# A change to a kernel

A Trainium2 kernel in raw Bass. Each change is traced through the code before it is run; then its result is given, and at the end why.

## The inputs

From the reference program:

~~~python
kernel_name = 'mk_flamingo_gated_d2_seqx_r8_5703f4'
~~~

The reference program's inputs, by name, type and shape:

~~~text
x: float32 [2, 512, 128]
ctx_768: float32 [2, 154, 96]
mask_BxS2_bk0: bool [2, 154]
g_xattn: float32 [2]
g_ffn: float32 [2]
L0_xattn_ln_x_g: float32 [96]
L0_xattn_ln_x_b: float32 [96]
L0_xattn_ln_l_g: float32 [128]
L0_xattn_ln_l_b: float32 [128]
L0_xattn_qn_g: float32 [64]
L0_xattn_kn_g: float32 [64]
L0_xattn_Wq: float32 [128, 128]
L0_xattn_Wkv: float32 [256, 96]
L0_xattn_Wlkv: float32 [256, 128]
L0_xattn_Wo: float32 [128, 128]
L0_xattn_bo: float32 [128]
L0_ffn_Wr: float32 [128, 8]
L0_ffn_Wg: float32 [8, 128, 512]
L0_ffn_Wu: float32 [8, 128, 512]
L0_ffn_Wd: float32 [8, 512, 128]
L1_xattn_wq: float32 [128, 128]
L1_xattn_bq: float32 [128]
L1_xattn_wk: float32 [96, 128]
L1_xattn_bk: float32 [128]
L1_xattn_wv: float32 [96, 128]
L1_xattn_bv: float32 [128]
L1_xattn_wo: float32 [128, 128]
L1_xattn_bo: float32 [128]
L1_ffn_Ws1: float32 [128, 512]
L1_ffn_bs1: float32 [512]
L1_ffn_Ws2: float32 [256, 128]
L1_ffn_bs2: float32 [128]
L1_ffn_We1: float32 [12, 128, 768]
L1_ffn_be1: float32 [12, 768]
L1_ffn_We2: float32 [12, 384, 128]
L1_ffn_be2: float32 [12, 128]
L1_ffn_Wr: float32 [128, 12]
L1_ffn_br: float32 [12]
~~~

## The kernel

This version passes the check below. Parts that the changes do not touch are left out, as marked.

~~~python
import math
from contextlib import ExitStack
import concourse.bass as bass
from concourse import mybir
from concourse.alu_op_type import AluOpType as ALU
ACT = mybir.ActivationFunctionType
AX = mybir.AxisListType
F32 = mybir.dt.float32
F32R = mybir.dt.float32r
U8 = mybir.dt.uint8
I32 = mybir.dt.int32
P = 128
B, S, D = 2, 512, 128
T = B * S // P
TB = S // P
N = B * S
CK, DC = 154, 96
# ... lines 18 to 21 left out
E0, E1 = 8, 12
LN_EPS = 1e-5
RMS_EPS2 = 1e-16
TAU = 1.5
DEPTH_SCALE = 1.0 / 12 ** 0.5
BIG = 1e30
LO = 16
BANKS = 8
COLS = 512
class Layer:
    def __init__(self, experts, blocks, function, shared_blocks):
        self.experts, self.blocks, self.function = experts, blocks, function
        self.shared_blocks = shared_blocks
# ... lines 35 to 40 stand in the diff
            return 4 + r // self.shared_blocks, r % self.shared_blocks, self.shared_blocks
        return s // self.blocks, s % self.blocks, self.blocks
    def last_steps(self):
        return self.steps + 2 * self.shared_blocks
def flamingo(nc, A, out):
    with ExitStack() as ctx:
        def sb(name, shape, dt=F32):
            return ctx.enter_context(nc.sbuf_tensor(name, shape, dt))
        def sem(name):
            return ctx.enter_context(nc.semaphore(name))
        xres = sb("xres", [P, T, D])
        z = sb("z", [P, T, D])
        zT = sb("zT", [P, N])
# ... lines 54 to 71 left out
        tg = sb("tg", [P, 4])
# ... lines 73 to 78 left out
        br = sb("br", [P, E1])
# ... lines 80 to 92 left out
        be2 = sb("be2", [P, P])
# ... lines 94 to 106 left out
        k_a = sb("k_a", [P, 5120], F32R)
        k_b = sb("k_b", [P, 1024], F32R)
        v_a = sb("v_a", [P, 4352])
# ... lines 110 to 115 stand in the diff
        comb_w = sb("comb_w", [P, T, 13])
        biases = sb("biases", [P, 2, 6])
        selp = sb("selp", [P, 2, P], F32R)
        selpk = sb("selpk", [P, P], F32R)
        raw = sb("raw", [P, 2, 1536])
        wh = sb("wh", [P, 2, 1536], F32R)
        wl = sb("wl", [P, 2, 1536], F32R)
        zh, zl = q_s[:, 0:N], q_s[:, N:2 * N]
        free = qkv[:, :, :].rearrange("p t c -> p (t c)")
        hh = q_s[:, 2 * N:3 * N].rearrange("p (a n) -> p a n", a=2)
        hl = q_s[:, 3 * N:4 * N].rearrange("p (a n) -> p a n", a=2)
        act_out = free[:, 0:N].rearrange("p (a n) -> p a n", a=2)
        yT = free[:, 2 * N:3 * N]
        oT = zT
        cbs = probs[:, 0:2, :]
        ytmp = probs[:, 2:4, :]
        rcp = z[0:64, TB:T, :].rearrange("p t d -> p (t d)")
        ps = ctx.enter_context(nc.psum_tensor("ps", [P, BANKS, COLS], F32))
        dve_link, act_link, pool_link = sem("dve_link"), sem("act_link"), sem("pool_link")
        x_in, ctx_in, w0_in, vec_in, w1_in = (sem(n) for n in ("x_in", "ctx_in", "w0_in", "vec_in", "w1_in"))
        const_ready, zeroed = sem("const_ready"), sem("zeroed")
        var_ready, rstd_ready, z_ready, zT_psum, zT_ready = (
            sem(n) for n in ("var_ready", "rstd_ready", "z_ready", "zT_psum", "zT_ready"))
        gate_ready = sem("gate_ready")
        wT_psum, wT_ready, cT_psum, cT_ready, cz_ready = (
            sem(n) for n in ("wT_psum", "wT_ready", "cT_psum", "cT_ready", "cz_ready"))
        proj_psum, proj_used, cproj_psum, cproj_used = (
            sem(n) for n in ("proj_psum", "proj_used", "cproj_psum", "cproj_used"))
        ss_ready, rn_ready = sem("ss_ready"), sem("rn_ready")
        staged, turn_psum, turned_a, turned_v = (sem(n) for n in ("staged", "turn_psum", "turned_a", "turned_v"))
        kv_ready = sem("kv_ready")
        mx_psum, mx_used, zh_ready, zl_ready = (sem(n) for n in ("mx_psum", "mx_used", "zh_ready", "zl_ready"))
        q1_psum, kv1_psum, k1_staged, k1_psum, k1_ready, v1_ready, q1_staged, q1_turned = (
# ... lines 149 to 155 stand in the diff
        route_psum, gap_ready, e_ready, comb_staged, comb_psum, comb_ready = (
            sem(n) for n in ("route_psum", "gap_ready", "e_ready", "comb_staged", "comb_psum", "comb_ready"))
        y_turned, y_added, out_done = sem("y_turned"), sem("y_added"), sem("out_done")
        ffn_sem = [{n: sem(f"{n}_{i}") for n in (
            "w_in_a", "w_in_b", "w_high", "up_split", "w_split", "g_ready", "u_ready", "act_ready", "hid_ready", "hh_ready",
            "hl_ready", "down_done", "y_used", "y_summed", "c_ready", "c_copied")} for i in range(2)]
        HEAD_START = {"hid_ready": 1, "hl_ready": 2, "down_done": 2, "y_used": 2, "c_copied": 2}
        LAYERS = [Layer(E0, 4, ACT.Silu, 0), Layer(E1, 3, ACT.Gelu, 2)]
        def bcast(ap, *shape):
            return ap.broadcast_to(list(shape))
        def linked(eng, link):
            count = [0]
            def do(ins, wait=True):
                count[0] += 1
                ins.then_inc(link, 1)
                if wait:
                    eng.wait_ge(link, count[0])
# ... lines 173 to 188 left out
        OWN = (5, 7)
        KEYS1, PROJECT0, TURN0, ROUTE0 = 3, 14, 17, 19
        PROJECT1, TURN1, ROUTE1 = 26, 33, 37
        LEAD = 3
        block = ctx.enter_context(nc.Block())
        @block.sync
        def _(sp):
            x_rows = A["x"].rearrange("b (t p) d -> p (b t) d", p=P)
            sp.dma_start(xres[:, :, :], x_rows).then_inc(x_in, 16)
# ... lines 198 to 200 left out
            for dst, src in (
# ... lines 202 to 205 left out
                sp.dma_start(dst, src).then_inc(w0_in, 16)
# ... lines 207 to 224 left out
            def expert_loads(layer, e, b):
                into = ffn_sem[layer][("w_in_a", "w_in_b")[b]]
                w = LAYERS[layer].blocks * P
                if layer == 0:
# ... lines 229 to 232 left out
                    down = A["L0_ffn_Wd"][e, :, :]
                else:
                    sp.dma_start(raw[:, b, 0:2 * w], A["L1_ffn_We1"][e, :, :].rearrange("a p n -> p (a n)")).then_inc(into, 32)
                    down = A["L1_ffn_We2"][e, :, :]
# ... lines 237 to 265 left out
            sp.wait_ge(ffn_sem[0]["w_split"], E0)
            first_loads(1)
            later_loads(1)
            sp.wait_ge(ffn_sem[1]["w_split"], E1 - 1)
# ... lines 270 to 278 left out
        def turned_to0(i):
            if i < 4:
                part, packed = divmod(i, 2)
# ... lines 282 to 285 left out
            part, h = divmod(r - 2, 2)
            return k_a0[:, part, b, h, P:5 * P].rearrange("p (a k) -> p a k", a=4)
        def turned_from0(i, a):
            if i < 4:
                part, packed = divmod(i, 2)
# ... lines 291 to 295 left out
            part, h = divmod(r - 2, 2)
# ... lines 297 to 319 left out
        def _(pool):
# ... lines 321 to 345 left out
            for m in range(2):
                tiles = slice(TB * m, TB * m + TB)
# ... lines 348 to 369 left out
            def ffn(layer, between):
                L, q = LAYERS[layer], ffn_sem[layer]
                def split_up(e, k, b, blocks):
# ... lines 373 to 376 left out
                    if layer == 1:
                        cols = slice(6 * e, 6 * e + 2 * blocks) if isinstance(e, int) else bass.ds(6 * e, 6)
# ... lines 379 to 382 left out
                def split_down(e, b, blocks):
                    cols = slice(2 * blocks * P, 3 * blocks * P)
# ... lines 385 to 389 left out
                    pool.tensor_tensor(wl[:, b, cols], raw[:, b, cols], wh[:, b, cols].bitcast(F32),
                                       ALU.subtract).then_inc(q["w_split"], 1)
                def add_y(m, n):
                    pool.wait_ge(q["y_used"], m + 3)
                    pool.wait_ge(q["y_summed"], m + 1)
                    part = yT[:, n * COLS:(n + 1) * COLS]
                    pool.tensor_tensor(part, part, ytmp[:, n, :], ALU.add).then_inc(q["y_summed"], 1)
                if layer == 1:
                    pool.wait_ge(beT_ready, 1)
                    pool.wait_ge(ffn_sem[0]["down_done"], LAYERS[0].pairs * LAYERS[0].steps + 2)
# ... lines 400 to 403 left out
                with pool.Fori(0, L.pairs - 1) as k:
                    for b in range(2):
                        used = L.steps * k + (b + 1) * 2 * L.blocks
                        pool.wait_ge(q["hid_ready"], used + 1)
# ... lines 408 to 410 left out
                        pool.wait_ge(q["down_done"], used + 2)
                        split_down(2 * k + 2 + b, b, L.blocks)
                k = L.pairs - 1
                for b in range(2):
                    used = L.steps * k + (b + 1) * 2 * L.blocks
                    if b == 0 and L.shared_blocks:
                        pool.wait_ge(q["hid_ready"], used + 1)
# ... lines 418 to 420 left out
                    if b == 0 and L.shared_blocks:
                        pool.wait_ge(q["down_done"], used + 2)
# ... lines 423 to 426 left out
            def gap_exponential(count):
                pool.wait_ge(gap_ready, count)
                pool.tensor_tensor(small[:, 15, 0:T], euler[:, :], small[:, 15, 0:T], ALU.pow).then_inc(e_ready, 1)
            def before_layer0():
# ... lines 431 to 436 left out
                pool.sem_inc(ffn_sem[0]["y_summed"], 2)
# ... lines 438 to 443 left out
                    last = pool.memset(v_a1[:, b, :, :].rearrange("p a (r s) -> p a r s", s=136)[:, :, :, 64:72], 1.0)
                last.then_inc(zeroed, 1)
            def before_layer1():
# ... lines 447 to 453 stand in the diff
            power(9, rstd[:, TB:T], half[:, 0:TB])
            ffn(1, before_layer1)
        @block.scalar
        def _(act):
            def copy(dst, src):
                return act.activation(dst, src, ACT.Copy)
            def gate(layer, k, s, last):
                L, q = LAYERS[layer], ffn_sem[layer]
                u, j, blocks = L.place(s, last)
                g = L.steps * k + s
                act.wait_ge(q["g_ready"], g + 1)
                act.wait_ge(q["hid_ready"], max(g, 1) if isinstance(g, int) else g)
                bias = 0.0
                if layer == 1:
                    act.wait_ge(q["up_split"], 2 * k + u // 2 + 1)
                    bias = biases[:, (u // 2) % 2, blocks + j:blocks + j + 1]
                act.activation(act_out[:, s % 2, :], ps[:, s % 2, :], L.function, bias=bias)\
                    .then_inc(q["act_ready"], 1)
# ... lines 472 to 499 stand in the diff
                        between[u]()
                    act.wait_ge(scores_ready, base + u + 1)
                    if u >= 4:
# ... lines 503 to 505 left out
            def turned_tokens(index, m, bank, parts):
                act.wait_ge(zT_psum, 2 * index + m + 1)
                cols = slice(m * COLS, (m + 1) * COLS)
                copy(zT[:, cols], ps[:, bank, :]).then_inc(zT_ready, 1)
                if parts:
                    copy(zh[:, cols], ps[:, bank, :]).then_inc(zh_ready, 1)
# ... lines 512 to 518 stand in the diff
            copy(wcat[:, :], ps[:, 2, 0:3 * P])
            copy(wkvT[:, :], ps[0:DC, 3, 0:2 * P])
            copy(woT[:, :], ps[:, 3, 2 * P:3 * P]).then_inc(wT_ready, 1)
# ... lines 522 to 524 left out
            act.activation(cT[:, 0:2, :], ps[0:DC, 4, 0:2 * P].rearrange("p (b k) -> p b k", b=B), ACT.Identity,
                           scale=gain, bias=shift)
            copy(rT[:, 0:2, :], ps[0:DC, 5, 0:2 * P].rearrange("p (b k) -> p b k", b=B))
            for b in range(B):
                left = slice(2 * P + 32 * b, 2 * P + 32 * b + KR)
                for j in range(H0):
                    act.activation(cT[:, 2 + b, 64 * j:64 * j + KR], ps[0:DC, 4, left], ACT.Identity,
                                   scale=gain, bias=shift)
# ... lines 533 to 535 left out
            for m in range(2):
                act.wait_ge(zT_psum, m + 1)
                act.activation(zT[:, m * COLS:(m + 1) * COLS], ps[:, m, :], ACT.Identity,
                               scale=colv[:, 0:1], bias=colv[:, 1:2]).then_inc(zT_ready, 1)
# ... lines 540 to 543 left out
            for t in range(T):
                act.wait_ge(proj_psum, t + 1)
                copy(qkv[:, t, :], ps[:, t % 4, 0:3 * P]).then_inc(proj_used, 1)
# ... lines 547 to 559 left out
            for i in range(16):
# ... lines 561 to 563 left out
                copy(turned_to0(i), turned_bank0(i)).then_inc(turned_a, 1)
            for m in range(2):
                act.wait_ge(shift_psum, m + 1)
                copy(combT[:, m * COLS:(m + 1) * COLS], ps[:, m, :]).then_inc(shift_ready, 1)
# ... lines 568 to 575 left out
            for i in range(4):
                act.wait_ge(k1_psum, i + 1)
                bank = ps[:, 5 + i % 2, :].rearrange("p (g k) -> p g k", g=G1)
                if i >= 2:
                    copy(k_b1[:, i - 2, :, :], bank).then_inc(k1_ready, 1)
                    continue
                for j in range(4):
# ... lines 583 to 589 stand in the diff
            copy(beT[:, :], ps[:, 7, 0:76]).then_inc(beT_ready, 1)
            act.wait_ge(zeroed, 11)
            for b in range(B):
                copy(v_a1[:, b, :, :].rearrange("p a (r s) -> p a r s", s=136)[:, :, :, 0:8],
# ... lines 594 to 611 left out
                    queries(q1_full, t - 2)
            act.wait_ge(q1_full_psum, T)
            queries(q1_full, T - 1)
# ... lines 615 to 625 stand in the diff
            def turn(dst, src, rows=P):
                return pe.transpose(dst, src, ident[0:rows, 0:rows])
            def up(layer, k, s, last):
                L, q = LAYERS[layer], ffn_sem[layer]
                u, j, blocks = L.place(s, last)
                g = L.steps * k + s
# ... lines 632 to 634 left out
                if not isinstance(g, int) or g >= 2:
                    pe.wait_ge(q["act_ready"], g - 1)
                    pe.wait_ge(q["hl_ready"], g - 1)
                cols = slice(n * COLS, (n + 1) * COLS)
                for bank, at, done in ((s % 2, layer, "g_ready"), (2 + s % 4, 1 - layer, "u_ready")):
                    w = slice((at * blocks + j) * P, (at * blocks + j + 1) * P)
                    pe.matmul(ps[:, bank, :], wl[:, b, w], zh[:, cols], start=True, stop=False)
                    pe.matmul(ps[:, bank, :], wh[:, b, w], zl[:, cols], start=False, stop=False)
                    pe.matmul(ps[:, bank, :], wh[:, b, w], zh[:, cols], start=False, stop=True)\
                        .then_inc(q[done], 1)
            def turn_result(layer, m):
                q, units = ffn_sem[layer], 2 * LAYERS[layer].all_experts
                pe.wait_ge(q["y_summed"], units + m + 1)
# ... lines 648 to 692 stand in the diff
                    pe.wait_ge(z_ready, T * index + t + 1)
                    last = turn(ps[:, bank, t % TB * P:(t % TB + 1) * P], z[:, t, :])
# ... lines 695 to 709 left out
            def project_out(layer, m, w):
                pe.wait_ge(oT_ready, 4 * layer + 2 * m + 2)
                for t in range(TB * m, TB * m + TB):
                    last = pe.matmul(ps[:, OWN[m], t % TB * P:(t % TB + 1) * P], oT[:, t * P:(t + 1) * P], w,
                                     start=True, stop=True)
                last.then_inc(o_psum, 1)
            def turn_attended(layer, m):
                pe.wait_ge(res_ready, 2 * layer + m + 1)
# ... lines 718 to 731 stand in the diff
                pe.wait_ge(zh_ready, 2 * layer + m + 1)
                pe.wait_ge(zl_ready, 2 * layer + m + 1)
            def before_experts(layer):
                wait_parts(layer, 1)
                pe.wait_ge(comb_ready, 2 * layer + 2)
# ... lines 737 to 742 left out
            def turn_keys1(i):
                pe.wait_ge(k1_staged, 1)
                if i >= 2:
                    pe.wait_ge(k1_ready, i - 1)
# ... lines 747 to 757 left out
            turn(ps[:, 3, 2 * P:3 * P], wo0[:, :]).then_inc(wT_psum, 1)
# ... lines 759 to 831 left out
            attend(22, 0, scores0, values0,
                   {KEYS1: keys1, 11: lambda: pe.wait_ge(k1_staged, 1),
# ... lines 834 to 847 stand in the diff
            turn(ps[:, 7, 0:P], beR[:, :]).then_inc(beT_psum, 1)
            for m in range(2):
                turn_tokens(2, m, m)
                pe.wait_ge(zT_ready, 4 + m + 1)
                for t in range(TB * m, TB * m + TB):
                    last = pe.matmul(ps[:, 2 + m, t % TB * P:(t % TB + 1) * P], zT[:, t * P:(t + 1) * P],
                                     w1[:, 0, :], start=True, stop=True)
                last.then_inc(q1_psum, 1)
            pe.wait_ge(beT_ready, 1)
# ... lines 857 to 896 left out
            pe.wait_ge(v1_ready, 1)
            attend(40, 22, scores1, values1,
# ... lines 899 to 914 stand in the diff
            do = linked(dve, dve_link)
            def statistics(x, st, out_mv, parts):
                for i, (rows, m) in enumerate(parts):
                    do(dve.bn_stats(st[0:rows, m, :], x[0:rows, m, :]), i == len(parts) - 1)
                for i, (rows, m) in enumerate(parts):
                    do(dve.bn_aggr(out_mv[0:rows, m, :], st[0:rows, m, :]), i == len(parts) - 1)
            def variance(tiles, twice=False):
                statistics(xres, stats, mv, [(P, t) for t in tiles])
                part = slice(tiles[0], tiles[-1] + 1)
                var = mv[:, part, 1:2].rearrange("p t o -> p (t o)")
                a, c = (1 + LN_EPS, LN_EPS * LN_EPS) if twice else (1.0, LN_EPS)
                dve.tensor_scalar(rstd[:, part], var, a, c, ALU.mult, ALU.add).then_inc(var_ready, 1)
            def scale_tokens(tiles, count):
                dve.wait_ge(rstd_ready, count)
                for t in tiles:
                    dve.tensor_scalar(z[:, t, :], xres[:, t, :], mv[:, t, 0:1], rstd[:, t:t + 1],
                                      ALU.subtract, ALU.mult).then_inc(z_ready, 1)
# ... lines 932 to 937 left out
            def divide_by_sums(layer, b, i):
                dve.wait_ge(pv_done, (11 * b + (6, 11)[i], 22 + 20 * b + 10 * (i + 1))[layer])
                bank = ps[:, 4 + 2 * b + i, :]
                before = 4 * layer + 2 * b + i
                if before:
                    dve.wait_ge(oT_ready, before)
                do(dve.reciprocal(rcp, bank[64:P, :]))
                dve.tensor_tensor(oT[64 * i:64 * i + 64, b * COLS:(b + 1) * COLS], bank[0:64, :],
                                  rcp, ALU.mult).then_inc(oT_ready, 1)
            def add_attention(layer, m):
                dve.wait_ge(o_psum, 2 * layer + m + 1)
                part = xres[:, 4 * m:4 * m + 4, :].rearrange("p t d -> p (t d)")
                dve.scalar_tensor_tensor(out=part, in0=ps[:, OWN[m], :], scalar=tg[:, layer:layer + 1],
                                         in1=part, op0=ALU.mult, op1=ALU.add).then_inc(res_ready, 1)
                dve.wait_ge(res_ready, 2 * layer + m + 1)
            def low_tokens(layer, m):
                dve.wait_ge(zh_ready, 2 * layer + m + 1)
                cols = slice(m * COLS, (m + 1) * COLS)
                dve.tensor_tensor(zl[:, cols], ps[:, OWN[m], :], zh[:, cols].bitcast(F32), ALU.subtract)\
                    .then_inc(zl_ready, 1)
# ... lines 958 to 969 stand in the diff
                dve.tensor_tensor(part, part, ps[:, m, :], ALU.add).then_inc(y_added, 1)
                dve.wait_ge(y_added, 2 * layer + m + 1)
            def multiply(layer, k, s, last):
                bank = ps[:, 2 + s % 4, :]
                L, q = LAYERS[layer], ffn_sem[layer]
                u, j, blocks = L.place(s, last)
                g = L.steps * k + s
                dve.wait_ge(q["act_ready"], g + 1)
                dve.wait_ge(q["u_ready"], g + 1)
                if layer == 0:
                    ins = dve.tensor_tensor(bank, bank, act_out[:, s % 2, :], ALU.mult)
                else:
                    ins = dve.scalar_tensor_tensor(
# ... lines 983 to 1070 stand in the diff
                        weigh(k, u, s)
            do(dve.memset(crstd[:, :], 1.0))
            dve.wait_ge(ctx_in, 32)
            statistics(ctx_rows, cstats, cmv, [(P, 0), (P, 1), (KR, 2), (KR, 3)])
            do(dve.tensor_scalar(crstd[:, 0:2], cmv[:, 0:2, 1:2].rearrange("p a o -> p (a o)"), LN_EPS, None, ALU.add))
            dve.tensor_scalar(crstd[0:KR, 2:4], cmv[0:KR, 2:4, 1:2].rearrange("p a o -> p (a o)"), LN_EPS, None,
                              ALU.add).then_inc(var_ready, 1)
            dve.wait_ge(rstd_ready, 1)
            for m in range(4):
                rows = slice(0, P if m < 2 else KR)
                dve.tensor_scalar(ctx_z[rows, m, :], ctx_rows[rows, m, :], cmv[rows, m, 0:1], crstd[rows, m:m + 1],
                                  ALU.subtract, ALU.mult).then_inc(cz_ready, 1)
            dve.wait_ge(x_in, 16)
            variance(range(T), twice=True)
# ... lines 1085 to 1090 stand in the diff
            do(dve.tensor_scalar(gqk[:, :], gqk[:, :], HD0 ** -0.5, None, ALU.mult))
            dve.wait_ge(cproj_used, 2)
            ckeys = ckv[:, :, 0:P].rearrange("p m (h c) -> p m h c", h=H0)
            csq = stage[:, 0:4 * P].rearrange("p (m h c) -> p m h c", m=4, h=H0)
            do(dve.tensor_tensor(csq, ckeys, ckeys, ALU.mult))
            do(dve.tensor_reduce(css[:, :, :], csq, AX.X, ALU.add))
            dve.tensor_scalar(css[:, :, :], css[:, :, :], 1.0 / HD0, RMS_EPS2, ALU.mult, ALU.max).then_inc(var_ready, 1)
            qk = qkv[:, :, 0:2 * P].rearrange("p t (h c) -> p t h c", h=4)
            sq = stage[:, 0:2048].rearrange("p (t h c) -> p t h c", t=T, h=4)
            for m in range(2):
                tiles = slice(TB * m, TB * m + TB)
                dve.wait_ge(proj_used, TB * m + TB)
# ... lines 1103 to 1109 left out
            for rows, blocks, heads in ((slice(0, P), slice(0, 2), slice(0, 2)),
                                        (slice(0, 64), slice(2, 4), slice(0, 1)), (slice(64, P), slice(2, 4), slice(1, 2))):
                src = ckeys[rows, blocks, heads, :]
# ... lines 1113 to 1118 left out
            for m in range(2):
                tiles = slice(TB * m, TB * m + TB)
# ... lines 1121 to 1134 left out
                dve.tensor_tensor(q_lo.bitcast(F32R), qq, q_hi, ALU.subtract).then_inc(staged, 1)
# ... lines 1136 to 1145 left out
            for u in range(2 * T):
                t, h = divmod(u, 2)
                dve.wait_ge(mx_psum, u + 1)
                row = ps[:, 2 * (u % 4):2 * (u % 4) + 2, :].rearrange("p a n -> p (a n)")[:, 0:COLS + CK]
                dve.tensor_reduce(mx[:, t, h:h + 1], row, AX.X, ALU.max).then_inc(mx_used, 1)
            dve.wait_ge(mx_used, 2 * T)
            dve.wait_ge(zeroed, 1)
            dve.tensor_scalar(comb_st[:, :, 0:2].bitcast(F32R), mx[:, :, 0:H0],
                              -1.0, None, ALU.mult).then_inc(shift_staged, 1)
# ... lines 1155 to 1162 left out
            for rows, blocks, j in [(slice(0, P), slice(0, 2), None)] + \
                    [(slice(32 * j, 32 * j + 32), slice(2, 4), j) for j in range(4)]:
                heads = slice(0, H1) if j is None else slice(j, H1, 4)
                src = ckv[rows, blocks, 0:P].rearrange("p m (h d) -> p m h d", h=H1)[:, :, heads, :]
                dst = st_k1[rows, blocks, heads, :]
                do(dve.tensor_copy(dst[:, :, :, 0:8].bitcast(F32R), src))
                dve.tensor_copy(dst[:, :, :, 8:16].bitcast(F32R), src)
                dve.tensor_tensor(dst[:, :, :, 16:24].bitcast(F32R), src, dst[:, :, :, 0:8], ALU.subtract)
# ... lines 1171 to 1178 stand in the diff
            scale_tokens(range(0, TB), 8)
            variance(range(TB, T))
            scale_tokens(range(TB, T), 9)
            dve.wait_ge(zeroed, 9)
            for m in range(2):
                dve.wait_ge(q1_psum, m + 1)
                dst = qkv[:, 4 * m:4 * m + 4, 0:P]
# ... lines 1186 to 1188 left out
                src = dst.rearrange("p t (h d) -> p t h d", h=H1)
# ... lines 1190 to 1194 left out
            for t in range(T):
                for g in range(G1 + 1):
                    dve.wait_ge(mx1_psum, 5 * t + g + 1)
                    if g < G1:
                        dve.tensor_reduce(mx[:, t, 4 * g:4 * g + 4], ps[:, g, :].rearrange("p (j k) -> p j k", j=4),
                                          AX.X, ALU.max).then_inc(mx1_used, 1)
                    else:
                        dve.tensor_reduce(mx[:, t, H1:2 * H1], ps[:, 4 + t % 2, :].rearrange("p (h k) -> p h k", h=H1)
                                          [:, :, 0:KR], AX.X, ALU.max).then_inc(mx1_used, 1)
                dve.wait_ge(mx1_used, 5 * t + 5)
                do(dve.tensor_tensor(small[:, t % 2, 0:H1], mx[:, t, 0:H1], mx[:, t, H1:2 * H1], ALU.max))
# ... lines 1206 to 1213 stand in the diff
        "L0_xattn_ln_l_g", "L0_xattn_ln_l_b", "L0_xattn_qn_g", "L0_xattn_kn_g", "L0_xattn_Wq", "L0_xattn_Wkv",
        "L0_xattn_Wlkv", "L0_xattn_Wo", "L0_xattn_bo", "L0_ffn_Wr", "L0_ffn_Wg", "L0_ffn_Wu", "L0_ffn_Wd",
        "L1_xattn_wq", "L1_xattn_bq", "L1_xattn_wk", "L1_xattn_bk", "L1_xattn_wv", "L1_xattn_bv", "L1_xattn_wo",
# ... lines 1217 to 1232 left out
~~~

## The check

Each version is built for the chip and then run in the instruction-level simulator with its race detector on. The run must end, and the outputs must be finite and agree with the reference within bounds. A version can fail by a data race, a semaphore race, a deadlock, NaN or inf, wrong values, a read of memory that it has not written, or a refusal by the build. The simulator fills memory that was never written with NaN and refuses most reads of bytes that still belong to an earlier tile.

## Change 1, to the kernel above

~~~diff
--- before.py
+++ after.py
@@ -35,6 +35,7 @@
         self.pairs = experts // 2
         self.steps = 4 * blocks
         self.all_experts = experts + (1 if shared_blocks else 0)
+        self.first = blocks - 1
     def place(self, s, last):
         if last and s >= self.steps and self.shared_blocks:
             r = s - self.steps
@@ -110,6 +111,7 @@
         v_b = sb("v_b", [P, 1280])
         probs = sb("probs", [P, 4, COLS])
         mx = sb("mx", [P, T, 32])
+        top = sb("top", [P, T, 8])
         small = sb("small", [P, 16, T * 12])
         comb_st = sb("comb_st", [P, T, P])
         combT = sb("combT", [P, N], F32R)
@@ -149,7 +151,8 @@
             sem(n) for n in ("q1_psum", "kv1_psum", "k1_staged", "k1_psum", "k1_ready", "v1_ready", "q1_staged", "q1_turned"))
         q1_turn_psum, q1_full_psum, q1_full, mx1_psum, mx1_used, shift1_staged = (
             sem(n) for n in ("q1_turn_psum", "q1_full_psum", "q1_full", "mx1_psum", "mx1_used", "shift1_staged"))
-        beT_psum, beT_ready, yinit_psum, y_init = (sem(n) for n in ("beT_psum", "beT_ready", "yinit_psum", "y_init"))
+        beT_psum, beT_ready, bias_psum, bias_added, logits_ready = (
+            sem(n) for n in ("beT_psum", "beT_ready", "bias_psum", "bias_added", "logits_ready"))
         shift_staged, shift_psum, shift_ready = sem("shift_staged"), sem("shift_psum"), sem("shift_ready")
         scores_ready, probs_ready, pv_done = sem("scores_ready"), sem("probs_ready"), sem("pv_done")
         oT_ready, o_psum, res_ready = sem("oT_ready"), sem("o_psum"), sem("res_ready")
@@ -447,7 +450,7 @@
                 power(10, rstd[:, 0:TB], half[:, 0:TB])
                 power(11, rstd[:, TB:T], half[:, 0:TB])
                 gap_exponential(2)
-                pool.wait_ge(y_init, 2)
+                do(pool.memset(yT[:, :], 0.0))
                 pool.sem_inc(ffn_sem[1]["y_summed"], 2)
             ffn(0, before_layer0)
             power(8, rstd[:, 0:TB], half[:, 0:TB])
@@ -472,28 +475,38 @@
             def first_gates(layer):
                 for s in range(2):
                     gate(layer, 0, s, False)
+            def high(layer, k, s, last):
+                L, q = LAYERS[layer], ffn_sem[layer]
+                g = L.steps * k + s
+                act.wait_ge(q["hid_ready"], g + 2)
+                act.wait_ge(q["down_done"], g + 1)
+                copy(hh[:, s % 2, :], ps[:, 2 + s % 4, :]).then_inc(q["hh_ready"], 1)
+            def first_steps(layer, steps):
+                for s in steps:
+                    high(layer, 0, s, False)
+                    gate(layer, 0, s + 2, False)
             def ffn(layer):
                 L, q = LAYERS[layer], ffn_sem[layer]
-                def high(k, s, last):
-                    u, j, blocks = L.place(s, last)
-                    g = L.steps * k + s
-                    act.wait_ge(q["hid_ready"], g + 2)
-                    act.wait_ge(q["down_done"], g + 1)
-                    copy(hh[:, s % 2, :], ps[:, 2 + s % 4, :]).then_inc(q["hh_ready"], 1)
-                    if j == 0:
-                        m, n = 4 * k + u, u % 2
-                        act.wait_ge(q["c_ready"], m + 1)
-                        act.wait_ge(q["y_used"], m + 1)
-                        copy(cbs[:, n, :], ps[:, 6 + n, :]).then_inc(q["c_copied"], 1)
+                def combine_weights(k, u):
+                    m, n = 4 * k + u, u % 2
+                    act.wait_ge(q["c_ready"], m + 1)
+                    act.wait_ge(q["y_used"], m + 1)
+                    copy(cbs[:, n, :], ps[:, 7 - n, :]).then_inc(q["c_copied"], 1)
                 with act.Fori(0, L.pairs - 1) as k:
-                    for s in range(L.steps):
-                        high(k, s, False)
+                    for s in range(L.first, L.first + L.steps):
+                        high(layer, k, s, False)
+                        if s % L.blocks == 0:
+                            combine_weights(k, s // L.blocks - 1)
                         gate(layer, k, s + 2, False)
                 k = L.pairs - 1
-                for s in range(L.last_steps()):
-                    high(k, s, True)
+                for s in range(L.first, L.last_steps()):
+                    high(layer, k, s, True)
+                    u, j, _ = L.place(s, True)
+                    if j == 0:
+                        combine_weights(k, u - 1)
                     if s + 2 < L.last_steps():
                         gate(layer, k, s + 2, True)
+                combine_weights(k, u)
             def exponentials(units, base, bias_of, between):
                 for u in range(units):
                     if u in between:
@@ -512,7 +525,7 @@
             def combine_columns(count):
                 for m in range(2):
                     act.wait_ge(comb_psum, count + m + 1)
-                    copy(combT[:, m * COLS:(m + 1) * COLS], ps[:, OWN[m], :]).then_inc(comb_ready, 1)
+                    copy(combT[:, m * COLS:(m + 1) * COLS], ps[:, OWN[1], :]).then_inc(comb_ready, 1)
             act.wait_ge(vec_in, N_VEC)
             act.activation(tg[:, :], gates[:, :], ACT.Tanh).then_inc(gate_ready, 1)
             act.wait_ge(wT_psum, 1)
@@ -583,7 +596,9 @@
                     rows = slice(32 * j, 32 * j + 32)
                     last = copy(k_a1[rows, i, :, j, :], bank[rows, :, :])
                 last.then_inc(k1_ready, 1)
+            first_steps(0, (0, 1))
             turned_tokens(1, 1, OWN[1], True)
+            first_steps(0, (2,))
             combine_columns(0)
             ffn(0)
             act.wait_ge(beT_psum, 1)
@@ -615,11 +630,10 @@
             exponentials(40, 22, lambda u: pad1[:, :] if u % 5 == 4 else 0.0,
                          {TURN1 + 2: lambda: turned_tokens(3, 0, OWN[0], True)})
             first_gates(1)
+            first_steps(1, (0,))
             turned_tokens(3, 1, OWN[1], True)
+            first_steps(1, (1,))
             combine_columns(2)
-            for m in range(2):
-                act.wait_ge(yinit_psum, m + 1)
-                copy(yT[:, m * COLS:(m + 1) * COLS], ps[:, OWN[m], :]).then_inc(y_init, 1)
             ffn(1)
         @block.tensor
         def _(pe):
@@ -648,45 +662,56 @@
                 for t in range(TB):
                     last = turn(ps[:, m, t * P:(t + 1) * P], yT[:, (TB * m + t) * P:(TB * m + t + 1) * P])
                 last.then_inc(y_turned, 1)
-            def first_ups(layer):
-                for s in range(LEAD):
+            def down_biases():
+                for t in range(T):
+                    last = pe.matmul(ps[:, 2 + t // TB, t % TB * P:(t % TB + 1) * P],
+                                     combT[:, t * P:(t + 1) * P].bitcast(F32), be2[:, :], start=True, stop=True)
+                    if t % TB == TB - 1:
+                        last.then_inc(bias_psum, 1)
+            def down(layer, k, s, last):
+                L, q = LAYERS[layer], ffn_sem[layer]
+                u, j, blocks = L.place(s, last)
+                g = L.steps * k + s
+                m, b, n = 4 * k + u, (u // 2) % 2, u % 2
+                if j == 0:
+                    if n == 0:
+                        pe.wait_ge(q["w_split"], 2 * k + u // 2 + 1)
+                    pe.wait_ge(q["c_copied"], m + 2)
+                pe.wait_ge(q["hh_ready"], g + 1)
+                pe.wait_ge(q["hl_ready"], g + 3)
+                w = slice((2 * blocks + j) * P, (2 * blocks + j + 1) * P)
+                bank = ps[:, 6 + n, :]
+                pe.matmul(bank, wl[:, b, w], hh[:, s % 2, :], start=(j == 0), stop=False)
+                pe.matmul(bank, wh[:, b, w], hl[:, s % 2, :], start=False, stop=False)
+                pe.matmul(bank, wh[:, b, w], hh[:, s % 2, :], start=False, stop=(j == blocks - 1))\
+                    .then_inc(q["down_done"], 1)
+            def ups(layer, steps):
+                for s in steps:
                     up(layer, 0, s, False)
             def ffn(layer):
                 L, q = LAYERS[layer], ffn_sem[layer]
-                def spread(m, e, b, n):
-                    if n == 0:
-                        pe.wait_ge(q["w_split"], e + 1)
-                    pe.wait_ge(q["y_used"], m + 1)
-                    pe.matmul(ps[:, 6 + n, :], selp[:, b, :], combT[:, n * COLS:(n + 1) * COLS],
+                def spread(m, b, n):
+                    pe.wait_ge(q["y_used"], m + 2)
+                    pe.matmul(ps[:, 7 - n, :], selp[:, b, :], combT[:, n * COLS:(n + 1) * COLS],
                               start=True, stop=True).then_inc(q["c_ready"], 1)
-                def down(k, s, last):
+                def step(k, s, last):
                     u, j, blocks = L.place(s, last)
-                    g = L.steps * k + s
-                    m, b, n = 4 * k + u, (u // 2) % 2, u % 2
-                    if j == 0:
-                        pe.wait_ge(q["c_copied"], m + 3)
-                    pe.wait_ge(q["hh_ready"], g + 1)
-                    pe.wait_ge(q["hl_ready"], g + 3)
-                    w = slice((2 * blocks + j) * P, (2 * blocks + j + 1) * P)
-                    bank = ps[:, 6 + n, :]
-                    pe.matmul(bank, wl[:, b, w], hh[:, s % 2, :], start=(j == 0), stop=False)
-                    pe.matmul(bank, wh[:, b, w], hl[:, s % 2, :], start=False, stop=False)
-                    pe.matmul(bank, wh[:, b, w], hh[:, s % 2, :], start=False, stop=(j == blocks - 1))\
-                        .then_inc(q["down_done"], 1)
-                    if j == blocks - 1 and not (last and s + 1 == L.last_steps()):
-                        spread(m + 1, 2 * k + (u + 1) // 2, ((u + 1) // 2) % 2, (u + 1) % 2)
-                spread(0, 0, 0, 0)
+                    if j == blocks - 1:
+                        spread(4 * k + u, (u // 2) % 2, u % 2)
+                    down(layer, k, s, last)
                 with pe.Fori(0, L.pairs - 1) as k:
-                    for s in range(L.steps):
+                    for s in range(L.first, L.first + L.steps):
                         up(layer, k, s + LEAD, False)
-                        down(k, s, False)
-                k = L.pairs - 1
-                for s in range(L.last_steps()):
-                    if s + LEAD < L.last_steps():
+                        step(k, s, False)
+                k, total = L.pairs - 1, L.last_steps()
+                for s in range(L.first, total):
+                    if s + LEAD < total:
                         up(layer, k, s + LEAD, True)
-                    if s + 1 == L.last_steps():
+                    if s == total - 2 and layer == 1:
+                        down_biases()
+                    if s == total - 1:
                         turn_result(layer, 0)
-                    down(k, s, True)
+                    step(k, s, True)
                 turn_result(layer, 1)
             def turn_tokens(index, m, bank):
                 for t in range(TB * m, TB * m + TB):
@@ -718,14 +743,17 @@
                 turn_tokens(2 * layer + 1, m, OWN[m])
             def route(layer, m, w, experts):
                 pe.wait_ge(zT_ready, 4 * layer + 2 + m + 1)
+                pe.wait_ge(zl_ready, 2 * layer + m + 1)
                 for t in range(TB * m, TB * m + TB):
-                    last = pe.matmul(ps[:, OWN[m] - 1, t * 16:t * 16 + experts], zT[:, t * P:(t + 1) * P], w,
+                    last = pe.matmul(ps[:, OWN[m], t * 16:t * 16 + experts], zT[:, t * P:(t + 1) * P], w,
                                      start=True, stop=True)
                 last.then_inc(route_psum, 1)
             def turn_combine(layer):
                 pe.wait_ge(comb_staged, layer + 1)
                 for t in range(T):
-                    last = turn(ps[:, OWN[t // TB], t % TB * P:(t % TB + 1) * P], comb_st[:, t, :])
+                    if t == TB:
+                        pe.wait_ge(comb_ready, 2 * layer + 1)
+                    last = turn(ps[:, OWN[1], t % TB * P:(t % TB + 1) * P], comb_st[:, t, :])
                     if t % TB == TB - 1:
                         last.then_inc(comb_psum, 1)
             def wait_parts(layer, m):
@@ -834,14 +862,21 @@
                     PROJECT0: lambda: project_out(0, 0, woT[:, :]), TURN0: lambda: turn_attended(0, 0),
                     ROUTE0: lambda: route(0, 0, wr0[:, :], E0)})
             wait_parts(0, 0)
-            first_ups(0)
+            ups(0, range(LEAD))
+            pe.wait_ge(logits_ready, 1)
             turn_keys1(0)
             project_out(0, 1, woT[:, :])
             for i in range(1, 4):
                 turn_keys1(i)
+            pe.wait_ge(k1_ready, 4)
+            ups(0, (3,))
+            down(0, 0, 0, False)
             turn_attended(0, 1)
-            pe.wait_ge(k1_ready, 4)
+            down(0, 0, 1, False)
             route(0, 1, wr0[:, :], E0)
+            ups(0, (4,))
+            down(0, 0, 2, False)
+            ups(0, (5,))
             turn_combine(0)
             before_experts(0)
             ffn(0)
@@ -899,16 +934,16 @@
                    {PROJECT1: lambda: project_out(1, 0, w1[:, 1, :]), TURN1: lambda: turn_attended(1, 0),
                     ROUTE1: lambda: route(1, 0, wr1[:, :], E1)})
             wait_parts(1, 0)
-            first_ups(1)
+            ups(1, range(LEAD))
             project_out(1, 1, w1[:, 1, :])
+            down(1, 0, 0, False)
             turn_attended(1, 1)
+            down(1, 0, 1, False)
             route(1, 1, wr1[:, :], E1)
+            pe.wait_ge(logits_ready, 3)
+            ups(1, (3, 4))
             turn_combine(1)
             before_experts(1)
-            for m in range(2):
-                pe.matmul(ps[:, OWN[m], :], be2[:, :], combT[:, m * COLS:(m + 1) * COLS].bitcast(F32),
-                          start=True, stop=True).then_inc(yinit_psum, 1)
-            pe.wait_ge(y_init, 2)
             ffn(1)
         @block.vector
         def _(dve):
@@ -958,12 +993,21 @@
             def logits(layer, m, experts):
                 dve.wait_ge(route_psum, 2 * layer + m + 1)
                 tiles = slice(TB * m, TB * m + TB)
-                src = ps[:, OWN[m] - 1, 0:T * 16].rearrange("p (t e) -> p t e", t=T)[:, tiles, 0:experts]
+                src = ps[:, OWN[m], 0:T * 16].rearrange("p (t e) -> p t e", t=T)[:, tiles, 0:experts]
                 dst = small[:, 0, 0:T * experts].rearrange("p (t e) -> p t e", t=T)[:, tiles, :]
                 if layer == 0:
-                    do(dve.tensor_copy(dst, src))
+                    ins = dve.tensor_copy(dst, src)
                 else:
-                    do(dve.tensor_tensor(dst, src, br[:, :].unsqueeze(1).broadcast_to([P, TB, experts]), ALU.add))
+                    ins = dve.scalar_tensor_tensor(out=dst, in0=src, scalar=1.0 / TAU,
+                                                   in1=br[:, :].unsqueeze(1).broadcast_to([P, TB, experts]),
+                                                   op0=ALU.mult, op1=ALU.add)
+                ins.then_inc(logits_ready, 1)
+            def add_down_biases():
+                for m in range(2):
+                    dve.wait_ge(bias_psum, m + 1)
+                    part = xres[:, 4 * m:4 * m + 4, :].rearrange("p t d -> p (t d)")
+                    dve.tensor_tensor(part, part, ps[:, 2 + m, :], ALU.add).then_inc(bias_added, 1)
+                dve.wait_ge(bias_added, 2)
             def add_result(layer, m):
                 dve.wait_ge(y_turned, 2 * layer + m + 1)
                 part = xres[:, 4 * m:4 * m + 4, :].rearrange("p t d -> p (t d)")
@@ -983,88 +1027,100 @@
                         out=bank, in0=bank, scalar=biases[:, (u // 2) % 2, j:j + 1],
                         in1=act_out[:, s % 2, :], op0=ALU.add, op1=ALU.mult)
                 ins.then_inc(q["hid_ready"], 1)
+            def low(layer, k, s):
+                L, q = LAYERS[layer], ffn_sem[layer]
+                g = L.steps * k + s
+                dve.wait_ge(q["hid_ready"], g + 2)
+                dve.wait_ge(q["hh_ready"], g + 1)
+                dve.wait_ge(q["down_done"], g + 1)
+                dve.tensor_tensor(hl[:, s % 2, :], ps[:, 2 + s % 4, :], hh[:, s % 2, :].bitcast(F32),
+                                  ALU.subtract).then_inc(q["hl_ready"], 1)
             def attended(layer, experts, count):
+                def multiply0(s):
+                    multiply(layer, 0, s, False)
                 for i in range(2):
                     divide_by_sums(layer, 0, i)
                 add_attention(layer, 0)
                 variance(range(0, TB))
                 scale_tokens(range(0, TB), count)
+                divide_by_sums(layer, 1, 0)
+                low_tokens(layer, 0)
                 logits(layer, 0, experts)
-                low_tokens(layer, 0)
-                for i in range(2):
-                    divide_by_sums(layer, 1, i)
-                multiply(layer, 0, 0, False)
+                divide_by_sums(layer, 1, 1)
+                multiply0(0)
                 add_attention(layer, 1)
                 variance(range(TB, T))
-                multiply(layer, 0, 1, False)
+                multiply0(1)
+                low(layer, 0, 0)
                 scale_tokens(range(TB, T), count + 1)
+                multiply0(2)
+                low(layer, 0, 1)
                 low_tokens(layer, 1)
+                if layer == 0:
+                    multiply0(3)
                 logits(layer, 1, experts)
-            def choose(layer, experts):
+                choose(layer, experts, (lambda: low(0, 0, 2)) if layer == 0 else (lambda: multiply0(3)))
+                if layer == 0:
+                    multiply0(4)
+                low(layer, 0, LAYERS[layer].first)
+            def choose(layer, experts, meanwhile):
                 def v(i, n=experts):
                     return small[:, i, 0:T * n].rearrange("p (t e) -> p t e", t=T)
+                def over(x, n=experts):
+                    return x.unsqueeze(2).broadcast_to([P, T, n])
                 def row(i):
                     return small[:, i, 0:T]
-                def over(i, n=experts):
-                    return small[:, i, 0:T].unsqueeze(2).broadcast_to([P, T, n])
+                logit, first_hot, second_hot, hot, rest, weights = v(0), v(1), v(2), v(3), v(4), v(5)
                 first = rev[:, 0:experts].unsqueeze(1).broadcast_to([P, T, experts])
                 dve.wait_ge(const_ready, 7)
-                if layer == 1:
-                    do(dve.tensor_scalar(v(0), v(0), 1.0 / TAU, None, ALU.mult))
-                for i, source in ((0, 0), (1, 5)):
-                    do(dve.tensor_reduce(row(13 + i), v(source), AX.X, ALU.max))
-                    do(dve.tensor_tensor(v(3), v(source), over(13 + i), ALU.is_equal))
-                    do(dve.tensor_tensor(v(3), v(3), first, ALU.mult))
-                    do(dve.tensor_reduce(row(4), v(3), AX.X, ALU.max))
-                    do(dve.tensor_tensor(v(1 + i), v(3), over(4), ALU.is_equal))
+                dve.wait_ge(logits_ready, 2 * layer + 2)
+                for t in range(T):
+                    do(dve.max(top[:, t, :], logit[:, t, :]), t == T - 1)
+                dve.tensor_tensor(row(15), top[:, :, 1], top[:, :, 0], ALU.subtract).then_inc(gap_ready, 1)
+                for i, (source, chosen) in enumerate(((logit, first_hot), (rest, second_hot))):
+                    do(dve.tensor_tensor(hot, source, over(top[:, :, i]), ALU.is_equal))
+                    do(dve.tensor_tensor(hot, hot, first, ALU.mult))
+                    do(dve.tensor_reduce(row(14), hot, AX.X, ALU.max))
+                    do(dve.tensor_tensor(chosen, hot, over(row(14)), ALU.is_equal))
                     if i == 0:
-                        do(dve.scalar_tensor_tensor(out=v(5), in0=v(1), scalar=-BIG, in1=v(0), op0=ALU.mult, op1=ALU.add))
-                dve.tensor_tensor(row(15), row(14), row(13), ALU.subtract).then_inc(gap_ready, 1)
+                        do(dve.scalar_tensor_tensor(out=rest, in0=first_hot, scalar=-BIG, in1=logit,
+                                                    op0=ALU.mult, op1=ALU.add))
+                meanwhile()
                 dve.wait_ge(e_ready, layer + 1)
-                do(dve.tensor_scalar(row(6), row(15), 1.0, None, ALU.add))
-                do(dve.reciprocal(row(7), row(6)))
-                scale = DEPTH_SCALE if layer == 0 else 1.0
-                do(dve.tensor_scalar(row(7), row(7), tg[:, 2 + layer:3 + layer], scale, ALU.mult, ALU.mult))
-                do(dve.tensor_tensor(row(8), row(15), row(7), ALU.mult))
-                do(dve.tensor_tensor(v(9), v(1), over(7), ALU.mult))
-                do(dve.tensor_tensor(v(10), v(2), over(8), ALU.mult))
+                do(dve.tensor_scalar(row(12), row(15), 1.0, None, ALU.add), False)
+                do(dve.tensor_tensor(weights, second_hot, over(row(15)), ALU.mult))
+                do(dve.reciprocal(row(13), row(12)), False)
+                do(dve.tensor_tensor(weights, weights, first_hot, ALU.add))
+                for dst in (comb_w[:, :, 0:experts], comb_st[:, :, 0:experts].bitcast(F32R)):
+                    do(dve.scalar_tensor_tensor(out=dst, in0=over(row(13)), scalar=tg[:, 2 + layer:3 + layer],
+                                                in1=weights, op0=ALU.mult, op1=ALU.mult), dst is not comb_w)
                 cols = LAYERS[layer].all_experts
-                w = comb_w[:, :, 0:cols]
-                do(dve.tensor_tensor(comb_w[:, :, 0:experts], v(9), v(10), ALU.add))
-                if cols > experts:
-                    do(dve.tensor_copy(comb_w[:, :, experts:cols], tg[:, 3:4].unsqueeze(1).broadcast_to([P, T, 1])))
-                do(dve.tensor_copy(comb_st[:, :, 0:cols].bitcast(F32R), w))
-                dve.tensor_tensor(comb_st[:, :, LO:LO + cols].bitcast(F32R), w, comb_st[:, :, 0:cols], ALU.subtract)\
-                    .then_inc(comb_staged, 1)
+                dve.tensor_tensor(comb_st[:, :, LO:LO + cols].bitcast(F32R), comb_w[:, :, 0:cols], comb_st[:, :, 0:cols],
+                                  ALU.subtract).then_inc(comb_staged, 1)
             def ffn(layer):
                 L, q = LAYERS[layer], ffn_sem[layer]
-                def low(k, s):
-                    g = L.steps * k + s
-                    dve.wait_ge(q["hid_ready"], g + 2)
-                    dve.wait_ge(q["hh_ready"], g + 1)
-                    dve.wait_ge(q["down_done"], g + 1)
-                    dve.tensor_tensor(hl[:, s % 2, :], ps[:, 2 + s % 4, :], hh[:, s % 2, :].bitcast(F32),
-                                      ALU.subtract).then_inc(q["hl_ready"], 1)
                 def weigh(k, u, end):
                     m, n = 4 * k + u, u % 2
                     dve.wait_ge(q["down_done"], L.steps * k + end + 2)
                     dve.wait_ge(q["c_copied"], m + 3)
                     dve.wait_ge(q["y_summed"], m + 1)
                     dve.tensor_tensor(ytmp[:, n, :], ps[:, 6 + n, :], cbs[:, n, :], ALU.mult).then_inc(q["y_used"], 1)
-                low(0, 0)
+                start = L.first + 1
                 with dve.Fori(0, L.pairs - 1) as k:
-                    for s in range(1, L.steps + 1):
+                    for s in range(start, start + L.steps):
                         multiply(layer, k, s + 1, False)
-                        low(k, s)
+                        low(layer, k, s)
                         if s % L.blocks == 0:
                             weigh(k, s // L.blocks - 1, s)
                 k, total = L.pairs - 1, L.last_steps()
-                for s in range(1, total + 1):
+                for s in range(start, total + 1):
                     if s + 1 < total:
                         multiply(layer, k, s + 1, True)
                     if s < total:
-                        low(k, s)
+                        low(layer, k, s)
                     else:
+                        if layer == 1:
+                            add_down_biases()
                         add_result(layer, 0)
                     u, j, blocks = L.place(s - 1, True)
                     if j == blocks - 1:
@@ -1085,6 +1141,7 @@
             scale_tokens(range(T), 2)
             dve.wait_ge(vec_in, N_VEC)
             add_bias(0, bo0[:, :])
+            do(dve.tensor_scalar(tg[:, 2:3], tg[:, 2:3], DEPTH_SCALE, None, ALU.mult))
             do(dve.tensor_scalar(mask_row[:, :, :].rearrange("p b k -> p (b k)"), mask8[:, :], BIG, -BIG, ALU.mult, ALU.add))
             do(dve.tensor_scalar(mcol[:, :], mcol8[:, :], BIG, -BIG, ALU.mult, ALU.add))
             do(dve.tensor_tensor(gqk[:, :], gq[:, :], gk[:, :], ALU.mult))
@@ -1171,8 +1228,8 @@
                 last = dve.memset(dst[:, :, :, 24:25], 1.0)
             last.then_inc(k1_staged, 1)
             do(dve.tensor_scalar(b1[:, 0, :], b1[:, 0, :], HD1 ** -0.5, None, ALU.mult))
+            do(dve.tensor_scalar(br[:, :], br[:, :], 1.0 / TAU, None, ALU.mult))
             attended(0, E0, 6)
-            choose(0, E0)
             ffn(0)
             variance(range(0, TB))
             add_result(0, 1)
@@ -1206,8 +1263,10 @@
                 dve.tensor_scalar(st_q1[:, t, :, 24:25].rearrange("p h o -> p (h o)").bitcast(F32R),
                                   small[:, t % 2, 0:H1], -1.0, None, ALU.mult).then_inc(shift1_staged, 1)
             add_bias(2, b1[:, 3, :])
+            shared = tg[:, 3:4].unsqueeze(1).broadcast_to([P, T, 1])
+            do(dve.tensor_copy(comb_w[:, :, E1:E1 + 1], shared), False)
+            do(dve.tensor_copy(comb_st[:, :, E1:E1 + 1].bitcast(F32R), shared))
             attended(1, E1, 10)
-            choose(1, E1)
             ffn(1)
             add_result(1, 1)
 _INS = ["x", "ctx_768", "mask_BxS2_bk0", "g_xattn", "g_ffn", "L0_xattn_ln_x_g", "L0_xattn_ln_x_b",
~~~

### Trace

1. The diff in order:
 - `Layer.first` is added (3 for layer 0, 2 for layer 1).
 - SBUF `top` [P,T,8] is added.
 - `yinit_psum` and `y_init` give way to `bias_psum`, `bias_added`, `logits_ready`.
 - Pool memsets `yT`.
 - ACT gets `high`, `first_steps`, `combine_weights` (bank 7-n); both combine copies use bank 7.
 - PE gets `down_biases` (banks 2, 3), early `down`s and `spread` into 7-n; `route` moves to `OWN[m]` with a `zl_ready` wait.
 - DVE gets `low`, a reordered `attended`, `choose` on `dve.max`, `add_down_biases`, pre-scaled `tg[:,2:3]` and `br`, and an early column 12 in `comb_w` and `comb_st`.

2. Space and semaphores. `top` adds 256 bytes per partition and the semaphores grow by one. The semaphores are not near a printed limit.

3. `dve.max` sees 8 or 12 elements per token and gives the largest values in descending order. The last of the eight `do` calls waits for all eight writes. `rest` keeps unchosen logits exactly (0 times -BIG adds nothing), so `top[:, :, 1]` equals its maximum, ties included. Row 15 is top1 minus top0, as before.

4. Does `dst is not comb_w` drop a wait? `dst` is a slice, never the tensor, so the test is always true and both writes are waited for. The `False` cases are covered too: row 12 is waited for by the next `do` before `reciprocal`, and row 13 by the one after it. The low-part subtract finds everything landed.

5. Scales. Layer 0 formerly multiplied by `tg2 * DEPTH_SCALE`; `tg2` is now pre-scaled once. Layer 1 computes src/TAU + br/TAU. The shared column is tg3, unscaled as before. The DVE wait on `gate_ready` before the `tg` update lies in left-out lines, possibly in `add_bias`.

6. Could `route(0,0)` at unit 19 hang? It waits `zl_ready` 1, and DVE runs `divide_by_sums(0,1,0)` first, needing `pv_done` 17. The entry `11: pe.wait_ge(k1_staged, 1)` fits a hook run just before the value product of unit 11, the first of batch 1. Products 0..18 are then issued by hook 19, so 17 is met. In layer 1, hook 37 exceeds the 30 units needed for 52. The body of `attend` is left out; the printed hooks support no cycle.

7. Bank 5 now holds logits. `low_tokens` reads it before `zl_ready`, and `route` waits for that. PE waits `logits_ready` 1 before `turn_keys1(0)` and 3 before layer 1's up 3. Bank 7 follows the same order; combine half 2 waits `comb_ready` 2*layer+1.

8. Layer 0 start.
 - PE: ups 0,1,2, `turn_keys1(0)`, `project_out`, `turn_keys1` 1 to 3, up 3, down 0, turn, down 1, route, up 4, down 2, up 5.
 - ACT: high 0 (`hid_ready` 2), gate 2, high 1 (3), gate 3 (`g_ready` 4, already issued), turned tokens, high 2 (`down_done` 3, down 0), gate 4.
 - DVE: multiply 0, attention, multiply 1, low 0, scale, multiply 2, low 1, `low_tokens`, multiply 3, logits, low 2 in `choose`, multiply 4, low 3.
 Down 0 needs `hl_ready` 3 = head start 2 plus low 0. Down 1 needs 4, before `low_tokens`. Down 2 needs 5, from low 2. Low 3 needs high 3, after the combine copies, whose `comb_staged` precedes it. No cycle.

9. Down 0 now needs `w_split` 1 before `gap_ready`. Would Pool's `between` block it? The four left-out lines before the loop would fit two splits under one `for` and then `between()`. PE's early ups already needed the up split before `power(11)`. The exact order is unseen and no hang is shown.

10. Do ups 4 and 5 read `zh`'s second half too early? They are u=1, n=1, and follow `route(0,1)`, which waited `zl_ready` 2; DVE had itself waited `zh_ready` 2. Layer 1's ups 3 and 4 follow the same wait at 4.

11. Layer 1 start. Down 0 has low 0; turn; down 1 has high 1 after turned tokens, then low 1 before `low_tokens`. Ups 3,4 release gate 3, and multiply 3 runs in `choose`. Low 2 follows the combine copies. It closes.

12. Banks 6 and 7. `spread(m)` writes 7-n after `y_used` m+2, which is head start 2 plus weigh m-1, the last reader. Down m+1 in that bank waits `c_copied` (m+1)+2, the copy of m. Down 0 of layer 0 in bank 6 follows `k1_ready` 4. `weigh` waits `c_copied` m+3.

13. Loops, layer 0. PE and ACT run s=3..18, DVE 4..19. Spreads fall at 3,7,11,15, copies and weighs at 4,8,12,16, so u=0..3 each. The next trip starts at g=19 and 20, contiguous. The final trip has total 16: copies at 4,8,12 and one after.

14. Layer 1 tail: total 16, spreads at 2,5,8,11,13,15; copies at 3,6,9,12,14 and the end. At s=15 `turn_result` needs `y_summed` 27, sums through m=24, weighed at DVE s=14. The last spread waits `y_used` 27, also met. `w_split` 13 was taken by down 12 before the spread at 13.

15. `selp[b]` may be refilled by Pool. If that is in `split_down`, it follows `down_done` used+2, and the spread precedes the last down on PE; matmuls complete in order, as the Trainium skill's TensorE page states. The filling line is left out, but `w_split` was the semaphore that guarded its reader.

16. `down_biases` at s=14 writes banks 2, 3, last used by steps 12 and 13; down 13 waited `hl_ready` for low 13. The slices use start=True on disjoint columns and nothing accumulates, which the PSUM page of the Trainium skill allows. Swapping operands gives tokens by D, matching `xres`. DVE waits per bank, then for `bias_added` 2.

17. The `yT` memset follows `gap_ready` 2, long after layer 0's turn and the q1 rows; Pool's link wait precedes the `y_summed` increment.

18. Forecast: the riskiest access is `spread` into the other accumulator bank, closed by `pe.wait_ge(q["y_used"], m + 2)` and `pe.wait_ge(q["c_copied"], m + 2)`. Left-out Pool lines keep a small hang or race risk. A pass is expected.

Verdict before the run: it passes the check (chance of passing: 80 in 100).

### Result

The version passed the check.

## Why change 1 passed

A near version failed with a data race:

~~~text
PsumBankConflict: PSUM bank conflict (core 0): PE WRITE(ps) and the earlier DVE READ(ps) both use PSUM bank 5, partitions 0-31, and nothing orders them: the earlier instruction is DVE instruction #154 and engine PE is only synchronized with DVE instructions through #153.
Prior Instruction I-3617 : DVE TensorCopy wait:S[route_psum]>=1 out=[dt.float32@small_set:[[1536, 128], [1, 32]]] in=[dt.float32@ps_set+2560:[[4096, 128], [16, 4], [1, 8]]]  update:S[dve_link]++1
[cut]
~~~

From that version to this one:

~~~diff
--- before.py
+++ after.py
@@ -152,6 +152,6 @@
         q1_turn_psum, q1_full_psum, q1_full, mx1_psum, mx1_used, shift1_staged = (
             sem(n) for n in ("q1_turn_psum", "q1_full_psum", "q1_full", "mx1_psum", "mx1_used", "shift1_staged"))
-        beT_psum, beT_ready, bias_psum, bias_added = (
-            sem(n) for n in ("beT_psum", "beT_ready", "bias_psum", "bias_added"))
+        beT_psum, beT_ready, bias_psum, bias_added, logits_ready = (
+            sem(n) for n in ("beT_psum", "beT_ready", "bias_psum", "bias_added", "logits_ready"))
         shift_staged, shift_psum, shift_ready = sem("shift_staged"), sem("shift_psum"), sem("shift_ready")
         scores_ready, probs_ready, pv_done = sem("scores_ready"), sem("probs_ready"), sem("pv_done")
@@ -864,4 +864,5 @@
             wait_parts(0, 0)
             ups(0, range(LEAD))
+            pe.wait_ge(logits_ready, 1)
             turn_keys1(0)
             project_out(0, 1, woT[:, :])
@@ -940,4 +941,5 @@
             down(1, 0, 1, False)
             route(1, 1, wr1[:, :], E1)
+            pe.wait_ge(logits_ready, 3)
             ups(1, (3, 4))
             turn_combine(1)
@@ -995,9 +997,10 @@
                 dst = small[:, 0, 0:T * experts].rearrange("p (t e) -> p t e", t=T)[:, tiles, :]
                 if layer == 0:
-                    do(dve.tensor_copy(dst, src))
+                    ins = dve.tensor_copy(dst, src)
                 else:
-                    do(dve.scalar_tensor_tensor(out=dst, in0=src, scalar=1.0 / TAU,
-                                                in1=br[:, :].unsqueeze(1).broadcast_to([P, TB, experts]),
-                                                op0=ALU.mult, op1=ALU.add))
+                    ins = dve.scalar_tensor_tensor(out=dst, in0=src, scalar=1.0 / TAU,
+                                                   in1=br[:, :].unsqueeze(1).broadcast_to([P, TB, experts]),
+                                                   op0=ALU.mult, op1=ALU.add)
+                ins.then_inc(logits_ready, 1)
             def add_down_biases():
                 for m in range(2):
@@ -1071,4 +1074,5 @@
                 first = rev[:, 0:experts].unsqueeze(1).broadcast_to([P, T, experts])
                 dve.wait_ge(const_ready, 7)
+                dve.wait_ge(logits_ready, 2 * layer + 2)
                 for t in range(T):
                     do(dve.max(top[:, t, :], logit[:, t, :]), t == T - 1)
~~~

`logits` now reads `ps[:, OWN[m], ...]`. For layer 0's first half that is bank 5, and the later PE writes there need that read finished. The old `OWN[m] - 1` used bank 4 and read before `low_tokens`, so the `zl_ready` wait also covered the read. The change puts `low_tokens(layer, 0)` first, so `zl_ready` no longer proves that the logits were read.

`ins.then_inc(logits_ready, 1)` with `pe.wait_ge(logits_ready, 1)` before `turn_keys1(0)` closes this. The near version lacks both. Its message names the reader: a DVE TensorCopy waiting for `route_psum` 1, at element offset 2560 = 5 × 512. PE was synchronized only through DVE #153, one short of the read, #154. #153 is likely the `zl_ready` subtract. The PE writer is not named; it is likely `turn_keys1(0)`, since ACT takes the keys from `ps[:, 5 + i % 2, :]`.

In layer 1, value 3 marks `logits(1, 0)`, and up 3 writes bank 2 + 3 = 5. Removing that wait alone was not run. The deciding rule is in the message and the Trainium skill's PSUM page: two engines on one bank and quadrant must be ordered.

On a chip. No chip run of this version is shown, and a pass in the simulator leaves that open.

The trace in hindsight. The forecast was right. Step 7 decided it: it puts the logits in bank 5 and names the PE waits for `logits_ready` 1 and 3, though it does not say that `zl_ready` stopped covering the read. Step 18 ranked `spread` as riskiest; the near run shows the bank 5 read was a real one too. Recounted: values 17 and 52, y_summed 27, w_split 13, up banks and loop trips all hold. Steps 5, 6, 9 and 15 rested partly on left-out lines (the `gate_ready` wait, `attend`, Pool's order, the `selp` filling); the pass settles their doubts for the simulator only.

To carry over. When a PSUM read moves to another bank, or past the instruction whose semaphore used to cover it, find the next access to that bank and quadrant, reads included, on each other engine and check that its wait counts an increment made by that read or by a later instruction ordered after it.
